# Edge-masked graph multi-head attention with layer norm, stacked projections and residual

A Trainium2 kernel in Tile, and a series of changes to it. Each change is traced through the code, then its result is given.

The kernel normalises `x`, applies a ReLU, and streams 56 weight chunks through `raw` and `whl` tiles split into high and low planes, so that three matmuls per product keep close to fp32 accuracy. Edge weights are scattered into DRAM tables and selected into the mask `ma`, while `scan_sum`, `bound_max` and `bound` derive power-of-two scales for the float16 planes. A step loop over 48 softmax tiles then interleaves `do_S`, `do_ttr`, `do_exp`, the normalisation, the transposes and `av_mm` with matmuls that the generators `fill_qk` and `fill_o` issue by credit. Tiles rotate through the slots of their tag, each slot being reused only once every reader of its earlier tile is done, and generated semaphores order the engines. The output projection is added to the residual in `res` and stored.

## The inputs

The reference program's inputs, by name, type and shape:

~~~text
x: float32 [384, 1024]
src: int32 [6528]
dst: int32 [6528]
edge_type_5: int32 [6528]
L0_gnn_edge_type_weights: float32 [4]
L0_gnn_wq: float32 [1024, 1024]
L0_gnn_bq: float32 [1024]
L0_gnn_wk: float32 [1024, 1024]
L0_gnn_bk: float32 [1024]
L0_gnn_wv: float32 [1024, 1024]
L0_gnn_bv: float32 [1024]
L0_gnn_wiq: float32 [1024, 1024]
L0_gnn_biq: float32 [1024]
L0_gnn_wik: float32 [1024, 1024]
L0_gnn_bik: float32 [1024]
L0_gnn_wiv: float32 [1024, 1024]
L0_gnn_biv: float32 [1024]
L0_gnn_wo: float32 [1024, 1024]
L0_gnn_bo: float32 [1024]
~~~

## The kernel

This version passes the check below.

~~~python
from contextlib import ExitStack
import concourse.bass as bass
import concourse.tile as tile
from concourse import mybir
from concourse.masks import make_identity
from concourse._compat import with_exitstack
F32 = mybir.dt.float32
F32R = mybir.dt.float32r
I32 = mybir.dt.int32
F16 = mybir.dt.float16
PSC = 32768.0
BF16 = mybir.dt.bfloat16
AF = mybir.ActivationFunctionType
OP = mybir.AluOpType
AX = mybir.AxisListType
N, D, NT, KT, NP = 384, 1024, 3, 8, 8
E = 6528
EC = E // 128
CELLS = N * N
EPS = 1e-5
@with_exitstack
def gnn_kernel(ctx: ExitStack, tc: tile.TileContext, x, edges, erows, etw, wq, wk, wv, wiq, wik, wiv, wo,
               bcol, bo, out):
    nc = tc.nc
    const = ctx.enter_context(tc.tile_pool(name="const", bufs=1))
    big = ctx.enter_context(tc.tile_pool(name="big", bufs=1))
    wpool = ctx.enter_context(tc.tile_pool(name="wpool", bufs=4))
    work = ctx.enter_context(tc.tile_pool(name="work", bufs=2))
    psum = ctx.enter_context(tc.tile_pool(name="psum", bufs=2, space=bass.MemoryType.PSUM))
    dram = ctx.enter_context(tc.tile_pool(name="dram", bufs=1, space=bass.MemoryType.DRAM))
    ctx.enter_context(tc.manual_schedule())
    EB = 6
    NTAB, RNG = 3, EC // 3
    JI = [0, 1, 3, 5, 8, 11, 14, RNG]
    WARM = (24,2,0)
    DETECTS = (0, 3, 6, 2, 2, 2, 4, 4, 4, 2, 2, 2, 2, 2, 2, 2)
    def bank(tag):
        return psum.tile([128, 512], F32, tag=tag, name=tag, bufs={"g": 3, "s": 3}.get(tag, 1))
    def gtile(tag):
        return big.tile([128, 2, KT, N], F32R, tag=tag, name=tag)
    chunks = [("v", m) for m in range(8)] + [("q", m) for m in range(8)]
    chunks += [("iv", k) for k in range(8)] + [("k", m) for m in range(8)]
    for p in range(8):
        chunks += [("iq", p), ("ik", p)]
    chunks += [("o", k) for k in range(8)]
    W = {"v": wv, "q": wq, "k": wk, "iq": wiq, "ik": wik, "iv": wiv, "o": wo}
    raw, whl = {}, {}
    NCH = len(chunks)
    def load(w):
        if w >= NCH:
            return
        n, m = chunks[w]
        raw[w] = wpool.tile([128, D], F32, tag="raw", name="raw", bufs=4)
        nc.sync.dma_start(raw[w], W[n][m])
    def weight_scale(w):
        return {"iv": u_iv, "iq": u_iq, "o": u_o}.get(chunks[w][0])
    def split_hi(w, dst=None, dve=False):
        if w >= NCH:
            return
        if dst is None:
            t = wpool.tile([128, 2, D], F32R, tag="whl", name="whl", bufs=4)
            dst = t.rearrange("p a n -> p (a n)")
        sc = weight_scale(w)
        if sc is not None:
            dst = dst.bitcast(F16)
        whl[w] = dst[:, 0:D], dst[:, D:2 * D]
        hi = whl[w][0]
        if sc is not None:
            if dve:
                nc.vector.tensor_scalar(hi, raw[w], sc, None, op0=OP.mult)
            else:
                nc.scalar.activation(hi, raw[w], AF.Copy, scale=sc)
        elif dve:
            nc.vector.tensor_copy(hi, raw[w])
        else:
            nc.scalar.activation(hi, raw[w], AF.Copy)
    def split_lo(w, eng=None):
        if w < NCH:
            hi, lo = whl[w]
            sc = weight_scale(w)
            if sc is not None:
                nc.vector.scalar_tensor_tensor(lo, raw[w], sc, hi, op0=OP.mult, op1=OP.subtract)
            else:
                (eng or nc.vector).tensor_tensor(lo, raw[w], hi.bitcast(F32), OP.subtract)
    scan = big.tile([128, 3, D], F32, tag="g4", name="scan")
    SCANS = [("iv", i + 3, 1) for i in range(8)] + [("iq", i + 13, 1) for i in range(8)]
    SCANS += [("ik", at, 2) for at in (21, 22, 25, 26, 27, 28, 29, 30)] + [("o", i + 31, 1) for i in range(8)]
    def scan_buf(i):
        return scan[:, i % 3, :] if i < 16 else qF3[:, (i - 16) % 3, :]
    def scan_load(w):
        for i, (n, at, _) in enumerate(SCANS):
            if at == w:
                nc.sync.dma_start(scan_buf(i), W[n][i % 8])
    def scan_sum(w):
        for i, (n, at, r) in enumerate(SCANS):
            if at + 2 == w:
                x = scan_buf(i)
                nc.scalar.activation(x, x, AF.Square if n in ("iq", "ik") else AF.Abs,
                                     accum_out=l1[:, r, i % 8:i % 8 + 1])
    def exponent(t):
        nc.vector.tensor_scalar(t.bitcast(I32), t.bitcast(I32), 0x7F800000, None, op0=OP.bitwise_and)
    def power(t, u, src):
        nc.vector.tensor_reduce(t, src, axis=AX.X, op=OP.max)
        exponent(t)
        nc.vector.tensor_scalar(t, t, 2.0 ** -40, 2.0 ** -14, op0=OP.max, op1=OP.mult)
        nc.vector.reciprocal(u, t)
    def root_power(t, u, src):
        nc.vector.tensor_reduce(t, src, axis=AX.X, op=OP.add)
        nc.vector.tensor_scalar(t.bitcast(I32), t.bitcast(I32), 1, 0x7F800000, op0=OP.logical_shift_right,
                                op1=OP.bitwise_and)
        nc.vector.tensor_scalar(t, t, 2.0 ** -104, 2.0 ** 50, op0=OP.max, op1=OP.mult)
        nc.vector.reciprocal(u, t)
    def bound_of(w):
        return {8: (0, t_v, u_v, 0), 13: (1, t_iv, u_iv, 0), 16: (0, t_q, u_q, 1), 23: (1, t_iq, u_iq, 1),
                32: (0, t_k, u_k, 1), 33: (2, t_ik, u_ik, 1), 42: (1, t_o, u_o, 0)}.get(w)
    def bound_max(w):
        if bound_of(w):
            i, t, _, sq = bound_of(w)
            nc.vector.tensor_reduce(t, l1[:, i, :], axis=AX.X, op=OP.add if sq else OP.max)
    def bound(w):
        _, t, u, sq = bound_of(w)
        ps = bank("g")
        nc.tensor.transpose(ps[:, :128], t.to_broadcast([128, 128]), ident)
        (root_power if sq else power)(t, u, ps[:, :128])
    def bias_max():
        nc.vector.tensor_reduce(bmax, bc[:, 24:40].rearrange("p (a b) -> p a b", a=2), axis=AX.X, op=OP.max,
                                apply_absolute_value=True)
        ps = bank("g")
        for i in range(2):
            nc.tensor.transpose(ps[:, i * 128:i * 128 + 128], bmax[:, i:i + 1].to_broadcast([128, 128]), ident)
        nc.vector.tensor_reduce(bmax, ps[:, 0:256].rearrange("p (a b) -> p a b", a=2), axis=AX.X, op=OP.max)
    def score_scale(i, t, u, ta, tb, bias):
        nc.vector.scalar_tensor_tensor(t, ta, 2.0 ** 29, tb, op0=OP.mult, op1=OP.mult)
        nc.vector.tensor_tensor(t, t, bmax[:, i:i + 1], OP.add)
        exponent(t)
        nc.vector.tensor_scalar(t, t, 2.0 ** -14, 2.0 ** -50, op0=OP.mult, op1=OP.max)
        nc.vector.reciprocal(u, t)
        nc.vector.tensor_scalar(bias, bc[:, 24 + 8 * i:32 + 8 * i], u, None, op0=OP.mult)
    def split(w, lo_eng=None, dst=None, hi_dve=False):
        split_hi(w, dst, hi_dve)
        split_lo(w, lo_eng)
    G3 = gtile("g3")
    xall = G3.bitcast(F32).rearrange("p a k n -> p (a k n)")
    xt = [xall[:, t * D:(t + 1) * D] for t in range(NT)]
    xn = [xall[:, (NT + t) * D:(NT + t + 1) * D] for t in range(NT)]
    ert = work.tile([128, N], F32, tag="e", name="er", bufs=EB)
    er = ert[:, :2 * EC].bitcast(I32)
    for t in range(NT):
        nc.sync.dma_start(xt[t], x[t * 128:(t + 1) * 128, :])
    nc.sync.dma_start(er, erows)
    load(0)
    ed = const.tile([128, 3 * EC], I32, name="ed")
    nc.sync.dma_start(ed, edges)
    load(1)
    bc = const.tile([128, 48], F32, name="bc")
    nc.sync.dma_start(bc, bcol)
    ew = const.tile([128, 4], F32, name="ew")
    nc.sync.dma_start(ew, etw.partition_broadcast(128))
    ident = const.tile([128, 128], F32, name="ident")
    make_identity(nc, ident)
    upper = const.tile([128, 128], F32, name="upper")
    small = const.tile([128, 76], F32, name="small")
    epsc, sq, dump = (small[:, c:c + 1] for c in range(3))
    w8, vmax = small[:, 4:16], small[:, 16:24]
    t_v, u_v, t_iv, u_iv, t_v2, u_v2, t_o, u_o, t_sum, u_sum, t_out = (small[:, c:c + 1] for c in range(24, 35))
    bias_ao, bias_q, bias_k, bmax = small[:, 40:48], small[:, 48:56], small[:, 56:64], small[:, 64:66]
    t_q, u_q, t_iq, u_iq, u_c = (small[:, c:c + 1] for c in range(35, 40))
    neg_c, t_k, u_k, t_ik, u_ik, t_q2, u_q2, t_k2, u_k2, sc_q = (small[:, c:c + 1] for c in range(66, 76))
    l1 = const.tile([128, 3, 8], F32, name="l1")
    nc.vector.memset(epsc, EPS / 4)
    nc.scalar.activation(sq, epsc, AF.Sqrt)
    edge = const.tile([128, 4, EC], F32, name="edge")
    key, cnt, val = (edge[:, c, :] for c in range(3))
    idx = edge[:, 3, :].bitcast(I32)
    tmpe = ed.bitcast(F32).rearrange("p (a c) -> p a c", a=3)
    tabs = [dram.tile([CELLS + 128, 1], F32, name=f"tab{g}") for g in range(NTAB)]
    ma = const.tile([128, NT, N], F32, name="ma")
    krow = dram.tile([EC, 128], F32, name="krow")
    zero = work.tile([128, N], F32, tag="e", name="zero", bufs=EB)
    mbt = {}
    def mask_consts():
        nc.gpsimd.memset(upper, 1.0)
        nc.gpsimd.affine_select(upper, upper, pattern=[[1, 128]], compare_op=OP.is_gt, fill=0.0, base=0,
                                channel_multiplier=-1)
        nc.gpsimd.iota(dump.bitcast(I32), pattern=[[0, 1]], base=CELLS, channel_multiplier=1)
        nc.gpsimd.tensor_copy(w8[:, 8:9], dump.bitcast(I32))
        nc.gpsimd.memset(zero, 0.0)
    def mask_fill():
        nc.gpsimd.memset(ma, -3.0e38)
        for j in range(NT):
            nc.gpsimd.tensor_scalar(ma[:, j, j * 128:(j + 1) * 128], ident, 3.0e38, -3.0e38, op0=OP.mult, op1=OP.add)
    def table_clear(g):
        nc.sync.dma_start(tabs[g][:CELLS, :].rearrange("(j p m) o -> p j (m o)", p=128, m=N),
                          zero[:, None, :].to_broadcast([128, NT, N]))
    def mask_floats():
        nc.gpsimd.tensor_copy(ed.bitcast(F32), ed)
    def mask_keys():
        nc.gpsimd.tensor_scalar(tmpe[:, 0, :], tmpe[:, 0, :], float(N), None, op0=OP.mult)
        nc.gpsimd.tensor_tensor(key, tmpe[:, 0, :], tmpe[:, 1, :], OP.add)
    def softplus_a():
        nc.vector.tensor_scalar(w8[:, 0:4], ew, 0.0, None, op0=OP.max)
        nc.vector.scalar_tensor_tensor(w8[:, 4:8], ew, -1.0, ew, op0=OP.mult, op1=OP.min)
    def softplus_b():
        nc.scalar.activation(w8[:, 4:8], w8[:, 4:8], AF.Exp)
        nc.scalar.activation(w8[:, 4:8], w8[:, 4:8], AF.Ln, bias=1.0)
        nc.scalar.activation(sq, epsc, AF.Exp)
    def softplus_c():
        nc.vector.tensor_tensor(w8[:, 4:8], w8[:, 4:8], w8[:, 0:4], OP.add)
        nc.vector.tensor_scalar(w8[:, 4:8], w8[:, 4:8], 8.0, 1.0e-37, op0=OP.mult, op1=OP.max)
    def mask_values():
        t, ty = tmpe[:, 0, :], tmpe[:, 2, :]
        nc.gpsimd.tensor_scalar(val, ty, 0.0, w8[:, 7:8], op0=OP.is_equal, op1=OP.mult)
        for i in range(4):
            nc.gpsimd.tensor_scalar(t, ty, float(i + 1), w8[:, 4 + i:5 + i], op0=OP.is_equal, op1=OP.mult)
            nc.gpsimd.tensor_tensor(val, val, t, OP.add)
    krt = work.tile([128, N], F32, tag="e", name="kr", bufs=EB)
    kf = ert[:, :2 * EC]
    def key_rows():
        nc.gpsimd.tensor_copy(kf, er)
        nc.gpsimd.tensor_scalar(kf[:, :EC], kf[:, :EC], float(N), None, op0=OP.mult)
        nc.gpsimd.tensor_tensor(krt[:, :EC], kf[:, :EC], kf[:, EC:], OP.add)
        nc.sync.dma_start(krow.rearrange("c j -> (c j)").rearrange("(p e) -> p e", p=128), krt[:, :EC])
    rows = {}
    PA = 6
    sc_order = [r * RNG + j for j in range(RNG) for r in range(NTAB)]
    def parts(g):
        return [(r * RNG + g * PA, min(r * RNG + (g + 1) * PA, (r + 1) * RNG)) for r in range(NTAB)]
    krv = {}
    def key_load(g, s):
        if s == 0:
            t = work.tile([128, 2, NT, N], F32, tag="pt", name="rows")
            krv[g] = t.rearrange("p a k n -> p (a k n)")
        c0, c1 = parts(g)[s]
        dst = krv[g][:, s * PA * 128:(s * PA + c1 - c0) * 128]
        for c in range(c0, c1):
            rows[c] = krv[g][:, (s * PA + c - c0) * 128:(s * PA + c - c0 + 1) * 128]
        nc.sync.dma_start(dst, krow[c0:c1, :].rearrange("c j -> (c j)").partition_broadcast(128))
    def mask_base():
        for j in range(NT):
            d = work.tile([128, N], F32, tag="e", name="d", bufs=EB)
            nc.gpsimd.tensor_tensor(d[:, :128], ident, w8[:, 7:8].to_broadcast([128, 128]), OP.mult)
            blk = ma[:, j, j * 128:(j + 1) * 128]
            nc.gpsimd.tensor_tensor(blk, blk, d[:, :128], OP.add)
    def mask_detect(c):
        junk = work.tile([128, 128], mybir.dt.bfloat16, tag="junk", name="junk", bufs=2)
        nc.vector.scalar_tensor_tensor(junk, rows[c], key[:, c:c + 1], upper,
                                       op0=OP.is_equal, op1=OP.mult, accum_out=cnt[:, c:c + 1])
    def mask_index(j0, j1):
        k, n, i, t0 = (a.rearrange("p (r j) -> p r j", r=NTAB)[:, :, j0:j1] for a in (key, cnt, idx, tmpe[:, 0, :]))
        nc.vector.scalar_tensor_tensor(t0, n, 2.0 * CELLS, k, op0=OP.mult, op1=OP.add)
        nc.vector.tensor_scalar(i, t0, w8[:, 8:9], None, op0=OP.min)
    def mask_scatter(i):
        c = sc_order[i]
        nc.gpsimd.indirect_dma_start(out=tabs[c // RNG],
                                     out_offset=bass.IndirectOffsetOnAxis(ap=idx[:, c:c + 1], axis=0),
                                     in_=val[:, c:c + 1], in_offset=None)
    def mask_load(g):
        assert nsc[0] == EC
        if g % 2 == 0:
            mbt["t"] = work.tile([128, 2, NT, N], F32, tag="pt", name="mbs")
        mbt[g] = mbt["t"][:, g % 2, :, :]
        nc.gpsimd.dma_start(mbt[g], tabs[g][:CELLS, :].rearrange("(j p m) o -> p j (m o)", p=128, m=N))
    def mask_select(g):
        nc.vector.copy_predicated(ma, mbt[g].bitcast(I32), mbt[g])
    hT = gtile("g1")
    lnt = work.tile([128, N], F32, tag="e", name="lnt", bufs=EB)
    var, negm, root, vq, inv, rstd = (lnt[:, c:c + NT] for c in (4, 8, 12, 16, 20, 24))
    var = lnt[:, 1:2 * NT:2]
    rrow = work.tile([128, N], F32, tag="qp", name="rrow")
    def ln_bn(t, h):
        nc.vector.bn_stats(lnt[:, 30 + 12 * t + 6 * h:36 + 12 * t + 6 * h], xt[t][:, h * 512:(h + 1) * 512])
    def ln_mean(t):
        nc.vector.bn_aggr(lnt[:, 2 * t:2 * t + 2],
                          lnt[:, 30 + 12 * t:42 + 12 * t].rearrange("p (a b) -> p a b", a=2))
        if t < 2:
            nc.scalar.mul(negm[:, t:t + 1], lnt[:, 2 * t:2 * t + 1], -1.0)
    def ln_root():
        nc.scalar.activation(root, var, AF.Sqrt, bias=epsc, scale=0.25)
        nc.scalar.activation(vq, var, AF.Identity, bias=epsc, scale=0.25)
    def ln_rstd():
        nc.vector.reciprocal(inv, root)
        nc.vector.tensor_tensor(inv, inv, vq, OP.mult)
        nc.vector.tensor_tensor(root, root, inv, OP.add)
        nc.vector.reciprocal(rstd, root)
    def ln_row():
        ps = bank("t")
        for t in range(NT):
            nc.tensor.transpose(ps[:, t * 128:(t + 1) * 128], rstd[:, t:t + 1].to_broadcast([128, 128]), ident)
        nc.scalar.activation(rrow, ps[:, :N], AF.Copy)
    def ln_sub(t, c0, c1, eng):
        src, dst = xt[t][:, c0:c1], xn[t][:, c0:c1]
        if eng is nc.scalar:
            nc.scalar.activation(dst, src, AF.Identity, bias=negm[:, t:t + 1])
        elif eng is nc.gpsimd:
            nc.gpsimd.tensor_tensor(dst, src, lnt[:, 2 * t:2 * t + 1].to_broadcast([128, c1 - c0]), OP.subtract)
        else:
            nc.vector.tensor_scalar(dst, src, lnt[:, 2 * t:2 * t + 1], None, op0=OP.subtract)
    def ln_transpose(t):
        pss = []
        for half in range(2):
            ps = bank(("ss", "st", "ga")[t][half])
            for j in range(4):
                k = half * 4 + j
                nc.tensor.transpose(ps[:, j * 128:(j + 1) * 128], xn[t][:, k * 128:(k + 1) * 128], ident)
            pss.append(ps)
        return pss
    def ln_hi(t, half, ps, eng=None):
        hi = hT[:, 0, half * 4:half * 4 + 4, t * 128:(t + 1) * 128]
        if eng is None:
            nc.scalar.activation(hi, ps.rearrange("p (k n) -> p k n", k=4), AF.Relu)
        else:
            eng.tensor_scalar(hi, ps.rearrange("p (k n) -> p k n", k=4), 0.0, None, op0=OP.max)
    def ln_lo(t, half, ps):
        hi = hT[:, 0, half * 4:half * 4 + 4, t * 128:(t + 1) * 128]
        lo = hT[:, 1, half * 4:half * 4 + 4, t * 128:(t + 1) * 128]
        nc.vector.scalar_tensor_tensor(lo, ps.rearrange("p (k n) -> p k n", k=4), 0.0, hi.bitcast(F32),
                                       op0=OP.max, op1=OP.subtract)
    def warm(n):
        for i in range(n):
            ps = bank("g")
            nc.tensor.transpose(ps[:, :128], ident, ident)
    mask_consts()
    warm(WARM[0])
    ln_bn(0, 0)
    ln_bn(0, 1)
    ln_mean(0)
    ln_sub(0, 0, 512, nc.scalar)
    ln_sub(0, 512, D, nc.gpsimd)
    p0 = ln_transpose(0)
    warm(WARM[1])
    ln_bn(1, 0)
    ln_bn(1, 1)
    ln_mean(1)
    ln_sub(1, 0, 512, nc.scalar)
    ln_sub(1, 512, D, nc.gpsimd)
    ln_hi(0, 0, p0[0])
    ln_hi(0, 1, p0[1])
    key_rows()
    load(2)
    load(3)
    for s in range(NTAB):
        key_load(0, s)
    ln_bn(2, 0)
    ln_bn(2, 1)
    ln_mean(2)
    ln_sub(2, 0, 512, nc.vector)
    ln_sub(2, 512, D, nc.vector)
    p1 = ln_transpose(1)
    warm(WARM[2])
    ln_hi(1, 0, p1[0])
    ln_hi(1, 1, p1[1])
    p2 = ln_transpose(2)
    t0 = wpool.tile([128, 2, D], F32R, tag="whl", name="whl", bufs=4)
    whl[0] = (t0[:, 0, :], t0[:, 1, :])
    nc.vector.tensor_copy(t0[:, 0, 0:512], raw[0][:, 0:512])
    nc.scalar.activation(t0[:, 0, 512:D], raw[0][:, 512:D], AF.Copy)
    for c in (slice(0, 512), slice(512, D)):
        nc.gpsimd.tensor_tensor(t0[:, 1, c], raw[0][:, c], t0[:, 0, c].bitcast(F32), OP.subtract)
    load(4)
    ln_hi(2, 0, p2[0], nc.vector)
    ln_hi(2, 1, p2[1])
    ln_root()
    ln_lo(0, 0, p0[0])
    ln_lo(1, 0, p1[0])
    ln_lo(2, 0, p2[0])
    ln_lo(0, 1, p0[1])
    ln_lo(1, 1, p1[1])
    ln_lo(2, 1, p2[1])
    ln_rstd()
    softplus_a()
    mask_floats()
    split(1, nc.gpsimd)
    split_hi(2)
    softplus_b()
    mask_keys()
    def mm3(ps, lhi, llo, rhi, rlo, first, last):
        nc.tensor.matmul(ps, lhi, rhi, start=first, stop=False)
        nc.tensor.matmul(ps, lhi, rlo, start=False, stop=False)
        nc.tensor.matmul(ps, llo, rhi, start=False, stop=last)
    def colmm(ps, w, src, k):
        hi, lo = whl[w]
        mm3(ps[:, :N], hi[:, k * 128:(k + 1) * 128], lo[:, k * 128:(k + 1) * 128],
            src[:, 0, k, :], src[:, 1, k, :], k == 0, k == KT - 1)
    def evac_row(ps, m, hi, lo, bias):
        f = work.tile([128, N], F32, tag="e", name="f", bufs=EB)
        nc.vector.tensor_tensor(f, ps[:, :N], rrow, OP.mult)
        nc.scalar.activation(hi, f, AF.Identity, bias=bias)
        nc.scalar.activation(lo, hi.bitcast(F32), AF.Square, accum_out=l1[:, 0, m:m + 1])
        post.append(lambda: nc.vector.scalar_tensor_tensor(lo, f, bias, hi.bitcast(F32), op0=OP.add, op1=OP.subtract))
    def evac_f(ps, dst, m, bias):
        f = work.tile([128, N], F32, tag="e", name="f", bufs=EB)
        nc.vector.tensor_tensor(f, ps[:, :N], rrow, OP.mult)
        nc.scalar.activation(dst[:, m, :], f, AF.Identity, bias=bias)
        nc.scalar.activation(f, dst[:, m, :], AF.Square if dst is qF else AF.Abs, accum_out=l1[:, 0, m:m + 1])
    def planes_of(k, dst, src, u):
        if 0 <= k < KT:
            nc.scalar.activation(dst[:, 0, k, :], src[:, k, :], AF.Copy, scale=u)
            post.append(lambda: nc.vector.scalar_tensor_tensor(dst[:, 1, k, :], src[:, k, :], u, dst[:, 0, k, :],
                                                               op0=OP.mult, op1=OP.subtract))
    w = 0
    pend, post = [], []
    def flush(last=False):
        while pend:
            pend.pop(0)()
        while last and post:
            post.pop(0)()
    def slot_head(w):
        if w > 0:
            split_hi(w + 2)
        planes_of(w - 9, vT, vF, u_v)
        if w > 16:
            planes_of(w - 17, qT, qF, u_q)
        if w != 1:
            flush()
        scan_sum(w)
        bound_max(w)
        split_lo(w + 2)
        while post:
            post.pop(0)()
        load(w + 5)
        scan_load(w)
    def bounds(w):
        if bound_of(w):
            bound(w)
        if w == 10:
            bias_max()
        if w == 23:
            score_scale(0, t_q2, u_q2, t_q, t_iq, bias_q)
            nc.vector.scalar_tensor_tensor(sc_q, t_q, t_iq, u_q2, op0=OP.mult, op1=OP.mult)
        if w == 33:
            score_scale(1, t_k2, u_k2, t_k, t_ik, bias_k)
            nc.vector.tensor_tensor(u_c, u_q2, u_k2, OP.mult)
            nc.vector.scalar_tensor_tensor(neg_c, t_q2, -0.125, t_k2, op0=OP.mult, op1=OP.mult)
        if w == 42:
            nc.vector.tensor_tensor(t_out, t_out, t_o, OP.mult)
    def proj(src, dst, bidx, extra=None):
        nonlocal w
        for m in range(8):
            slot_head(w)
            ps = bank("g")
            if w == 0:
                al = (0, N)
                for a, b, ks, (n0, n1) in ((0, 0, range(KT), (0, 256)), (0, 0, range(KT), (256, N)),
                                           (1, 0, range(4), al), (0, 1, range(4), al), (1, 0, range(4, KT), al),
                                           (0, 1, range(4, KT), al)):
                    for k in ks:
                        nc.tensor.matmul(ps[:, n0:n1], whl[0][a][:, k * 128:(k + 1) * 128], src[:, b, k, n0:n1],
                                         start=(a == b == k == n0 == 0), stop=(b == 1 and k == KT - 1))
            else:
                for k in range(KT):
                    colmm(ps, w, src, k)
                    if w == 1 and k == 3:
                        ln_row()
                        flush()
                    if k == 6:
                        bounds(w)
                    if w == 26 and k == 3:
                        v2_scale()
            if bidx != 1:
                pend.append(lambda ps=ps, m=m: evac_f(ps, dst, m, bc[:, bidx * 8 + m:bidx * 8 + m + 1]))
            else:
                pend.append(lambda ps=ps, m=m: evac_row(ps, m, dst[:, 0, m, :], dst[:, 1, m, :],
                                                        bc[:, bidx * 8 + m:bidx * 8 + m + 1]))
            if extra:
                extra(m)
            w += 1
    def extra_v(m):
        detect(m)
    def detect(s):
        if s == 0:
            softplus_c()
            mask_values()
        if s < NTAB:
            table_clear(s)
        if 3 <= s < 6:
            key_load(1, s - 3)
        if 9 <= s < 12:
            key_load(2, s - 9)
        detects(DETECTS[s])
        if s >= 3:
            scatters(2)
        residual(s - 8)
    res = big.tile([128, NT, D], F32, tag="g5", name="res")
    xb = [res[:, t, :] for t in range(NT)]
    bob = {}
    def residual(k):
        if k == 0:
            t = work.tile([128, 2, 2, N], F32R, tag="ks", name="bot")
            bob["b"] = t.bitcast(F32).rearrange("p a k n -> p (a k n)")[:, 0:D]
            nc.sync.dma_start(bob["b"], bo.partition_broadcast(128))
        if 1 <= k < 4:
            nc.sync.dma_start(xb[k - 1], x[(k - 1) * 128:k * 128, :])
    def residual_add(i):
        y = res[:, i // 2, i % 2 * 512:i % 2 * 512 + 512]
        nc.gpsimd.tensor_tensor(y, y, bob["b"][:, i % 2 * 512:i % 2 * 512 + 512], OP.add)
    nde = [0]
    def detects(n):
        for i in range(nde[0], min(EC, nde[0] + n)):
            mask_detect(sc_order[i])
            if i + 1 == NTAB * JI[1]:
                mask_index(JI.pop(0), JI[0])
            nde[0] = i + 1
    def extra_q(m):
        if m == 5:
            mask_fill()
        detect(8 + m)
    nsc = [0]
    def scatters(n):
        for _ in range(n):
            if nsc[0] < EC:
                mask_scatter(nsc[0])
                nsc[0] += 1
    def staged(tag):
        g = gtile(tag).rearrange("p a k n -> p (a k n)")
        f = g.bitcast(F32)[:, 0:KT * N]
        return f, f.rearrange("p (k n) -> p k n", k=KT), \
            g.bitcast(F16)[:, 2 * KT * N:].rearrange("p (a k n) -> p a k n", a=2, k=KT)
    qF = None
    _, vF, vT = staged("g2")
    proj(hT, vF, 2, extra_v)
    f, qF, qT = staged("g3")
    qF3 = f.rearrange("p (c n) -> p c n", c=3)
    proj(hT, qF, 0, extra_q)
    accs = [bank("ssstag"[i]) for i in range(6)]
    for k in range(8):
        slot_head(w)
        hi, lo = whl[w]
        for t in range(NT):
            for h in range(2):
                mm3(accs[t * 2 + h], vT[:, 0, k, t * 128:(t + 1) * 128], vT[:, 1, k, t * 128:(t + 1) * 128],
                    hi[:, h * 512:(h + 1) * 512], lo[:, h * 512:(h + 1) * 512], k == 0, k == KT - 1)
        bounds(w)
        detects(2)
        scatters(2)
        if k == 0:
            mask_base()
        w += 1
    vhl = None
    def v2_early():
        tv = work.tile([128, 512], F32, tag="aof", name="tv")
        nc.scalar.activation(tv, accs[5], AF.Copy)
        accs[5] = tv
    def v2_max(i):
        nc.vector.tensor_reduce(vmax[:, i:i + 1], accs[i], axis=AX.X, op=OP.max, apply_absolute_value=True)
    def v2_top():
        nc.vector.tensor_tensor(u_sum, u_v, u_iv, OP.mult)
        nc.vector.tensor_tensor(t_sum, t_v, t_iv, OP.mult)
        nc.vector.tensor_scalar(bias_ao, bc[:, 40:48], u_sum, None, op0=OP.mult)
        nc.vector.tensor_reduce(vmax[:, 6:7], bias_ao, axis=AX.X, op=OP.max, apply_absolute_value=True)
        nc.vector.tensor_reduce(t_v2, vmax[:, 0:7], axis=AX.X, op=OP.max)
    def v2_scale():
        ps = bank("g")
        nc.tensor.transpose(ps[:, :128], t_v2.to_broadcast([128, 128]), ident)
        power(t_v2, u_v2, ps[:, :128])
        nc.vector.tensor_scalar(bias_ao, bias_ao, u_v2, 0.5, op0=OP.mult, op1=OP.mult)
        nc.vector.scalar_tensor_tensor(t_out, t_v2, 2.0, t_sum, op0=OP.mult, op1=OP.mult)
    def mask_scale():
        for j in range(NT):
            nc.vector.tensor_scalar(ma[:, j, :], ma[:, j, :], u_c, -3.0e38, op0=OP.mult, op1=OP.max)
    def v2_evac(i):
        t, h = divmod(i, 2)
        hi, lo = (vhl[:, t, h * 8:h * 8 + 8, s, :] for s in range(2))
        a = accs[i].rearrange("p (a b) -> p a b", a=8)
        nc.scalar.activation(hi, a, AF.Copy, scale=u_v2)
        post.append(lambda: nc.vector.scalar_tensor_tensor(lo, a, u_v2, hi, op0=OP.mult, op1=OP.subtract))
    def extra_k(m):
        nonlocal vhl
        if m == 1:
            vhl = big.tile([128, NT, 2 * NP, 2, 64], F16, tag="g4", name="vhl")
        if m == 0:
            pend.extend((lambda i=i: v2_max(i)) for i in (3, 4))
            pend.append(v2_top)
        if m >= 2:
            pend.append(lambda: v2_evac((5, 0, 1, 2, 3, 4)[m - 2]))
        scatters(2)
        if m >= 5:
            mask_load(m - 5)
        if m >= 2:
            residual_add(m - 2)
    v2_early()
    for i in (5, 0, 1, 2):
        v2_max(i)
    kT = gtile("g2")
    proj(hT, kT, 1, extra_k)
    flush(True)
    ao = gtile("g1").bitcast(F16).rearrange("p a k n -> p (a k n)")[:, :2 * KT * N]
    ao = ao.rearrange("p (a k n) -> p a k n", a=2, k=KT)
    qk = {}
    gps = {}
    def qk_done(w):
        n, p = chunks[w]
        f = work.tile([128, 512], F32, tag="aof", name="f")[:, :N]
        pl = qk[n, p] = work.tile([128, 2, N], F16, tag="qp" if n == "iq" else "kp", name=n)
        sc, b = (sc_q, bias_q) if n == "iq" else (u_k2, bias_k)
        nc.scalar.activation(f, gps[w][:, :N], AF.Identity, scale=sc, bias=b[:, p:p + 1])
        nc.vector.tensor_copy(pl[:, 0, :], f)
        nc.gpsimd.tensor_tensor(pl[:, 1, :], f, pl[:, 0, :], OP.subtract)
    tasks, later = [], []
    def run_later():
        todo = later[:]
        later.clear()
        for f in todo:
            f()
    def run_tasks():
        while tasks:
            tasks.pop(0)()
    def qk_head(w):
        if pendq:
            pendq.pop(0)()
        if 0 < w - W0 < NTAB:
            mask_select(w - W0)
        split_hi(w + 2)
        eng = nc.gpsimd if (w + 2) % 2 == PAR else None
        if w + 2 >= WO:
            later.append(lambda: later.append(lambda: split_lo(w + 2)))
        elif eng is None and now[0] >= 0:
            later.append(lambda: split_lo(w + 2))
        else:
            split_lo(w + 2, eng)
        load(w + 5)
        scan_load(w)
        scan_sum(w)
        if w == W0:
            mask_select(0)
        if w == W0 + NTAB - 1:
            mask_scale()
        bound_max(w)
    def fill_qk():
        nonlocal w
        for p in range(8):
            for n in ("iq", "ik"):
                tasks.append(lambda w=w: qk_head(w))
                if now[0] < 0:
                    run_tasks()
                gps[w] = bank("g")
                src = qT if n == "iq" else kT
                for k in range(KT):
                    colmm(gps[w], w, src, k)
                    if k == 5:
                        bounds(w)
                    yield 3
                pendq.append(lambda w=w: qk_done(w))
                w += 1
        tasks.append(lambda: pendq.pop(0)())
    pendq = []
    W0 = 32
    WO = NCH - 8
    DT = (0, 1)
    PRE, STEP, UNIT = 72, 2.03, 0.1675
    WSTEPS = (35, 37, 41, 44, 47, 51)
    PAR, ODVE = 1, ()
    otile = {}
    oacc = {}
    KH = 4
    def wo_prep(k):
        dst = None
        if k == 4:
            otile[0] = gtile("g3").rearrange("p a k n -> p (a k n)")
        if 4 <= k < 7:
            g, b = otile[0], (k - 4) * 2048
            dst = g[:, b:b + 2048]
        split_hi(WO + k, dst, k in ODVE)
        later.append(lambda: later.append(lambda: split_lo(WO + k)))
        load(WO + k + 3)
    def omm(t, h, k, c=(0, 512)):
        hi, lo = (a[:, h * 512 + c[0]:h * 512 + c[1]] for a in whl[WO + k])
        mm3(oacc[t, h][:, c[0]:c[1]], ao[:, 0, k, t * 128:(t + 1) * 128], ao[:, 1, k, t * 128:(t + 1) * 128],
            hi, lo, k in (0, KH), k in (KH - 1, KT - 1))
    OT = [(0, 0), (0, 1), (1, 0), (1, 1), (2, 0), (2, 1)]
    OREADY = 18
    now = [-1]
    wready = [0, 0] + [99] * 6
    def ysum(a, c=(0, 512)):
        t, h = OT[a]
        y = xb[t][:, h * 512 + c[0]:h * 512 + c[1]]
        nc.vector.scalar_tensor_tensor(y, oacc[t, h][:, c[0]:c[1]], t_out, y, op0=OP.mult, op1=OP.add)
        return y
    ysums = []
    def flush_y(n=6):
        for _ in range(min(n, len(ysums))):
            ysum(ysums.pop(0))
    def fill_o():
        first = [(a, k) for c in (0, 2) for a in range(3) for k in (c, c + 1)]
        first += [(a, k) for a in range(3, 6) for k in range(KH)]
        for a, k in first:
            while now[0] < wready[k] or now[0] < 6 * k + OREADY:
                yield 0
            if k == 0:
                oacc[OT[a]] = bank("g")
            omm(*OT[a], k)
            if k == KH - 1:
                ysums.append(a)
            yield 4
        bank_step = (0, 0, 0, 49, 50)
        todo = [(a, k) for k in range(KH, 7) for a in (0, 1, 3, 4, 2)]
        while todo:
            ready = [q for q in todo if now[0] >= max(6 * q[1] + OREADY, wready[q[1]], bank_step[q[0]])]
            if not ready:
                yield 0
                continue
            a, k = ready[0]
            todo.remove(ready[0])
            if k == KH:
                oacc[OT[a]] = bank("gggss"[a])
            omm(*OT[a], k)
            yield 4
    st_ps, es, sts, tps, avs, aof = {}, {}, {}, {}, {}, {}
    S = 48
    def tile_of(i):
        p, r = divmod(i, 6)
        t, o = divmod(r, 2)
        return p, t, o
    TERMS = ((0, 0), (1, 0), (0, 1))
    def do_S(i):
        p, t, _ = tile_of(i)
        q, k = qk["iq", p], qk["ik", p]
        pair = [bank("s") for _ in range(2)]
        for j, (a, b) in enumerate(TERMS):
            for o in range(2):
                r = slice(o * 64, o * 64 + 64)
                nc.tensor.matmul(pair[o][:, :N], q[r, a, t * 128:(t + 1) * 128], k[r, b, :], start=(j == 0), stop=(j == 2))
        st_ps[i], st_ps[i + 1] = pair
    def do_ttr(i):
        t = tile_of(i)[1]
        e = es[i] = work.tile([128, N], F32, tag="e", name="e", bufs=EB)
        s = sts[i] = work.tile([128, 4], F32, tag="s", name="s", bufs=10)
        nc.vector.tensor_tensor_reduce(e, st_ps.pop(i)[:, :N], ma[:, t, :], neg_c, 3.0e38, OP.add, OP.min, s[:, 0:1])
    def do_exp(i):
        s = sts[i]
        nc.scalar.activation(es[i], es[i], AF.Exp, bias=s[:, 0:1], scale=-1.0, accum_out=s[:, 1:2])
    ptv = []
    def pt_setup():
        for _ in range(2):
            f = work.tile([128, 2, NT, N], F32, tag="pt", name="pt").rearrange("p a k n -> p (a k n)").bitcast(F16)
            ptv.extend(f[:, j * 6 * N:(j + 1) * 6 * N].rearrange("p (c n) -> p c n", c=6) for j in range(2))
    def do_norm(i):
        s = sts[i]
        nc.vector.reciprocal(s[:, 2:3], s[:, 1:2])
        if tile_of(i)[1] in DT:
            nc.vector.tensor_scalar(s[:, 2:3], s[:, 2:3], PSC, None, op0=OP.mult)
        else:
            nc.gpsimd.tensor_tensor(es[i], es[i], s[:, 2:3].to_broadcast([128, N]), OP.mult)
    planes = {}
    def do_high(i):
        planes[i] = work.tile([128, 2, N], F16, tag="pl", name="pl", bufs=4)
        nc.scalar.activation(planes[i][:, 0, :], es[i], AF.Copy, scale=sts[i][:, 2:3])
    def do_low(i):
        pl = planes[i]
        nc.vector.scalar_tensor_tensor(pl[:, 1, :], es.pop(i), sts[i][:, 2:3], pl[:, 0, :], op0=OP.mult, op1=OP.subtract)
    def pt_of(i):
        p, t, o = tile_of(i)
        return ptv[(2 * p + o) % 4], slice(t * 128, t * 128 + 128)
    def do_turn(i):
        pt, c = pt_of(i)
        nc.sync.dma_start_transpose(pt[:, :, c], planes.pop(i).rearrange("p a n -> p (a n)"))
    def turn_mm(i):
        ps = tps[i] = bank("t")
        for k in range(3):
            nc.tensor.transpose(ps[:, k * 128:(k + 1) * 128], es[i][:, k * 128:(k + 1) * 128], ident)
    def do_pt(i):
        pt, c = pt_of(i)
        hi, lo = (pt[:, s * 3:s * 3 + 3, c] for s in range(2))
        pv = tps.pop(i)[:, :N].rearrange("p (k n) -> p k n", k=3)
        nc.scalar.activation(hi, pv, AF.Copy, scale=PSC)
        later.append(lambda: nc.vector.scalar_tensor_tensor(lo, pv, PSC, hi, op0=OP.mult, op1=OP.subtract))
    def av_mm(p):
        ps = avs[p] = bank("a")
        for k in range(3):
            for j, (sv, sp) in enumerate(TERMS):
                for o in range(2):
                    h = 2 * p + o
                    nc.tensor.matmul(ps[o * 64:o * 64 + 64, :N], vhl[:, k, h, sv, :], ptv[h % 4][:, 3 * sp + k, :],
                                     start=(k == 0 and j == 0), stop=(k == 2 and j == 2))
    def do_ao(p):
        f = aof[p] = work.tile([128, 512], F32, tag="aof", name="aof")[:, :N]
        nc.scalar.activation(f, avs.pop(p)[:, :N], AF.Identity, scale=0.5 / PSC, bias=bias_ao[:, p:p + 1])
    def do_aos(p):
        nc.scalar.activation(ao[:, 0, p, :], aof[p], AF.Copy)
        nc.gpsimd.tensor_tensor(ao[:, 1, p, :], aof[p], ao[:, 0, p, :], OP.subtract)
    gens = [fill_qk(), fill_o()]
    credit = [0.0]
    def fill(n):
        credit[0] += n
        while credit[0] > 0 and gens:
            try:
                c = next(gens[0])
            except StopIteration:
                gens.pop(0)
                continue
            if c == 0:
                credit[0] = 0.0
                return
            credit[0] -= c
    fill(PRE)
    pt_setup()
    wp = 2
    t_at = {i + (5 if i < S - 2 else 4): i for i in range(S) if tile_of(i)[1] not in DT}
    a_at = {6 * p + 13 if p < 7 else 54: p for p in range(8)}
    for i in range(S + 12):
        now[0] = i
        scores = i < S and i % 2 == 0
        r = (STEP - 0.62 * scores - 0.33 * (i in t_at) - 1.6 * (i in a_at)) / UNIT
        fill(r / 2)
        if scores:
            do_S(i)
        fill(r / 2)
        if 0 <= i - 1 < S:
            do_ttr(i - 1)
        run_later()
        if 0 <= i - 4 < S and tile_of(i - 4)[1] in DT:
            do_low(i - 4)
        if 0 <= i - 2 < S:
            do_exp(i - 2)
        if 0 <= i - 3 < S:
            do_norm(i - 3)
            if tile_of(i - 3)[1] in DT:
                do_high(i - 3)
        if i in t_at:
            turn_mm(t_at[i])
        if i in a_at:
            av_mm(a_at[i])
        if i - 1 in t_at:
            do_pt(t_at[i - 1])
        if i - 1 in a_at:
            do_ao(a_at[i - 1])
        if i - 2 in a_at:
            do_aos(a_at[i - 2])
        run_tasks()
        if 0 <= i - 4 < S and tile_of(i - 4)[1] in DT:
            do_turn(i - 4)
        if i in WSTEPS:
            wo_prep(wp)
            wready[wp] = i + 3
            wp += 1
        flush_y()
    while gens:
        now[0] = 999
        fill(999)
    flush_y()
    def finish(a, c=(0, 512)):
        t, h = OT[a]
        y = ysum(a, c)
        nc.sync.dma_start(out[t * 128:(t + 1) * 128, h * 512 + c[0]:h * 512 + c[1]], y)
    for a in range(5):
        omm(*OT[a], 7)
        finish(a)
    for c in ((0, 256), (256, 512)):
        oacc[OT[5]] = bank("t" if c[0] else "a")
        for k in range(KH, 8):
            omm(*OT[5], k, c)
        finish(5, c)
def kernel(x, src, dst, edge_type_5, L0_gnn_edge_type_weights, L0_gnn_wq, L0_gnn_bq, L0_gnn_wk, L0_gnn_bk,
           L0_gnn_wv, L0_gnn_bv, L0_gnn_wiq, L0_gnn_biq, L0_gnn_wik, L0_gnn_bik, L0_gnn_wiv, L0_gnn_biv,
           L0_gnn_wo, L0_gnn_bo):
    import numpy as np
    import concourse.bacc as bacc
    from concourse.bass_utils import run_bass_kernel_spmd
    def rows(w):
        return np.ascontiguousarray(np.asarray(w).reshape(8, 128, 8, 128).transpose(0, 3, 2, 1)).reshape(8, 128, 1024)
    def cols(w):
        return np.ascontiguousarray(np.asarray(w).T).reshape(8, 128, 1024)
    ins = {
        "x": np.asarray(x),
        "edges": np.ascontiguousarray(np.concatenate(
            [np.asarray(a).reshape(EC, 128).T for a in (src, dst, edge_type_5)], axis=1)),
        "erows": np.ascontiguousarray(np.concatenate([np.asarray(a).reshape(128, EC) for a in (src, dst)], axis=1)),
        "etw": np.asarray(L0_gnn_edge_type_weights),
        "wq": rows(L0_gnn_wq), "wk": rows(L0_gnn_wk), "wv": rows(L0_gnn_wv),
        "wiq": rows(L0_gnn_wiq), "wik": rows(L0_gnn_wik),
        "wiv": cols(L0_gnn_wiv), "wo": cols(L0_gnn_wo),
        "bcol": np.ascontiguousarray(np.concatenate(
            [np.asarray(b).reshape(8, 128).T for b in (L0_gnn_bq, L0_gnn_bk, L0_gnn_bv, L0_gnn_biq, L0_gnn_bik, L0_gnn_biv)],
            axis=1)),
        "bo": np.asarray(L0_gnn_bo),
    }
    nc = bacc.Bacc("TRN2", target_bir_lowering=False, num_devices=1)
    arrays, args = {}, []
    for name, a in ins.items():
        arrays[f"in_{name}_dram"] = a
        args.append(nc.dram_tensor(f"in_{name}_dram", a.shape, mybir.dt.from_np(a.dtype), kind="ExternalInput").ap())
    args.append(nc.dram_tensor("out_0_dram", (N, D), F32, kind="ExternalOutput").ap())
    with tile.TileContext(nc) as tc:
        gnn_kernel(tc, *args)
    r = run_bass_kernel_spmd(nc, [arrays], core_ids=[0])
    return r.results[0]["out_0_dram"]
~~~

## The check

Each version is built for the chip and then run in the instruction-level simulator with its race detector on. The run must end, and the outputs must be finite and agree with the reference within bounds. A version can fail by a data race (a PSUM bank conflict among them), a semaphore race, a deadlock, NaN or inf, wrong values, a read of memory that it has not written, or a refusal by the build. The simulator fills memory that was never written with NaN and refuses most reads of bytes that still belong to an earlier tile. Tile gives a tile its slot at its first write; tiles of one tag take their slots in the order in which the code first writes them, while other ready work may be reordered; a deadlock over slots is found when the kernel is built.

## Change 1, to the kernel above

~~~diff
--- before.py
+++ after.py
@@ -646,7 +646,7 @@
     W0 = 32
     WO = NCH - 8
     DT = (0, 1)
-    PRE, STEP, UNIT = 72, 2.03, 0.1675
+    PRE, STEP, UNIT = 76, 2.03, 0.1675
     WSTEPS = (35, 37, 41, 44, 47, 51)
     PAR, ODVE = 1, ()
     otile = {}
~~~

This change raises `PRE` from 72 to 76, so `fill(PRE)` issues a little more of the `fill_qk` work before the step loop begins. Two things are to be checked: whether every `qk_done` that takes a recycled `qp` or `kp` slot leaves the `do_S` calls still reading that slot able to proceed, and whether `bound_max(42)` in `qk_head` is issued before `bounds(42)` in `fill_qk`.

`fill` advances `fill_qk` ceil(credit/3) times, eight per chunk, so 76 issues chunks 32 to 34 and two products of chunk 35. Tag `qp` has two slots: the plane of pair p+2 takes that of pair p, last read by `do_S(6p+4)`. Adding up `r`, `qk_done` for `iq` p+2 is issued at the end of step 4 for p=0 and of step 6p+3 for p=1 to 5; for `ik` it always follows `do_S(6p+4)`.

In the early case the vector copy into `pl` waits for `do_S(6p+4)`. That call needs planes already written and `s` banks freed by `do_ttr(6p+1)` and `do_ttr(6p+2)`, issued before the copy. The products still in front of it on TensorE belong to chunk 37+2p, split two heads earlier. Nothing it needs stands behind the copy, so no circle forms.

Advance 81 queues `qk_head(42)` once loop credit passes 164, in step 17, and that step's `run_tasks()` issues `bound_max(42)`. Advance 86, with `bounds(42)`, needs credit above 179: the sum is 178.4 after step 19, so it falls in step 20.

Verdict: it passes the check.

Result: the version passed the check.

## Change 2, to the kernel above

~~~diff
--- before.py
+++ after.py
@@ -485,8 +485,7 @@
     bob = {}
     def residual(k):
         if k == 0:
-            t = work.tile([128, 2, 2, N], F32R, tag="ks", name="bot")
-            bob["b"] = t.bitcast(F32).rearrange("p a k n -> p (a k n)")[:, 0:D]
+            bob["b"] = work.tile([128, D], F32, tag="bot", name="bot", bufs=1)
             nc.sync.dma_start(bob["b"], bo.partition_broadcast(128))
         if 1 <= k < 4:
             nc.sync.dma_start(xb[k - 1], x[(k - 1) * 128:k * 128, :])
~~~

This change gives the broadcast output bias its own single-buffered F32 tile under tag `bot`, in place of a bitcast view of an F32R tile under tag `ks`. Two things are to be checked: whether the new tile covers every column that `residual_add` reads from `bob["b"]`, and whether the `work` pool with tag `bot` in place of `ks` fits in SBUF.

`residual_add(i)` reads `bob["b"][:, i % 2 * 512:i % 2 * 512 + 512]`, which is columns 0 to 511 or 512 to 1023. The new tile is `[128, D]` with `D` = 1024 in F32, and the one DMA from `bo.partition_broadcast(128)` writes all 1024 columns of every partition. It is issued from `residual(0)`, at chunk 8; the first `residual_add` comes from `extra_k(2)`, at chunk 26. No other tile carries tag `bot`, so its single slot is never handed on, and every read finds the bias.

Tag `ks` held two slots of 2 × 2 × 384 × 4 = 6144 bytes, 12 KiB per partition, and no other tile used it. Tag `bot` takes 4096 bytes once. `work` is then `e` 9, `pt` 18, `pl` 6, `qp` and `kp` 3 each, `aof` 4, `bot` 4, and `junk` and `s` below 1, about 47.8 KiB. With `big` 96, `wpool` 48 and `const` about 7.5, that is some 199 of the roughly 208 KiB usable by the Trainium skill's SBUF page.

Verdict: it passes the check.

Result: the version passed the check.

## Change 3, on top of change 2

~~~diff
--- before.py
+++ after.py
@@ -29,7 +29,7 @@
     psum = ctx.enter_context(tc.tile_pool(name="psum", bufs=2, space=bass.MemoryType.PSUM))
     dram = ctx.enter_context(tc.tile_pool(name="dram", bufs=1, space=bass.MemoryType.DRAM))
     ctx.enter_context(tc.manual_schedule())
-    EB = 6
+    EB = 8
     NTAB, RNG = 3, EC // 3
     JI = [0, 1, 3, 5, 8, 11, 14, RNG]
     WARM = (24,2,0)
@@ -112,7 +112,7 @@
         nc.vector.reciprocal(u, t)
     def bound_of(w):
         return {8: (0, t_v, u_v, 0), 13: (1, t_iv, u_iv, 0), 16: (0, t_q, u_q, 1), 23: (1, t_iq, u_iq, 1),
-                32: (0, t_k, u_k, 1), 33: (2, t_ik, u_ik, 1), 42: (1, t_o, u_o, 0)}.get(w)
+                32: (0, t_k, u_k, 1), 33: (2, t_ik, u_ik, 1), 44: (1, t_o, u_o, 0)}.get(w)
     def bound_max(w):
         if bound_of(w):
             i, t, _, sq = bound_of(w)
@@ -431,7 +431,7 @@
             score_scale(1, t_k2, u_k2, t_k, t_ik, bias_k)
             nc.vector.tensor_tensor(u_c, u_q2, u_k2, OP.mult)
             nc.vector.scalar_tensor_tensor(neg_c, t_q2, -0.125, t_k2, op0=OP.mult, op1=OP.mult)
-        if w == 42:
+        if w == 44:
             nc.vector.tensor_tensor(t_out, t_out, t_o, OP.mult)
     def proj(src, dst, bidx, extra=None):
         nonlocal w
@@ -644,7 +644,8 @@
     pendq = []
     W0 = 32
     WO = NCH - 8
-    DT = (0, 1)
+    DT, RAW = (0, 1), (0, 1)
+    PB = 6
     PRE, STEP, UNIT = 72, 2.03, 0.1675
     WSTEPS = (35, 37, 41, 44, 47, 51)
     PAR, ODVE = 1, ()
@@ -720,32 +721,43 @@
                 nc.tensor.matmul(pair[o][:, :N], q[r, a, t * 128:(t + 1) * 128], k[r, b, :], start=(j == 0), stop=(j == 2))
         st_ps[i], st_ps[i + 1] = pair
     def do_ttr(i):
-        t = tile_of(i)[1]
+        t, o = tile_of(i)[1:]
         e = es[i] = work.tile([128, N], F32, tag="e", name="e", bufs=EB)
-        s = sts[i] = work.tile([128, 4], F32, tag="s", name="s", bufs=10)
-        nc.vector.tensor_tensor_reduce(e, st_ps.pop(i)[:, :N], ma[:, t, :], neg_c, 3.0e38, OP.add, OP.min, s[:, 0:1])
+        if o == 0:
+            sts[i] = sts[i + 1] = work.tile([128, 6], F32, tag="s", name="s", bufs=6)
+        nc.vector.tensor_tensor_reduce(e, st_ps.pop(i)[:, :N], ma[:, t, :], neg_c, 3.0e38, OP.add, OP.min,
+                                       sts[i][:, o:o + 1])
     def do_exp(i):
-        s = sts[i]
-        nc.scalar.activation(es[i], es[i], AF.Exp, bias=s[:, 0:1], scale=-1.0, accum_out=s[:, 1:2])
+        s, o = sts[i], i % 2
+        nc.scalar.activation(es[i], es[i], AF.Exp, bias=s[:, o:o + 1], scale=-1.0, accum_out=s[:, 2 + o:3 + o])
     ptv = []
     def pt_setup():
         for _ in range(2):
             f = work.tile([128, 2, NT, N], F32, tag="pt", name="pt").rearrange("p a k n -> p (a k n)").bitcast(F16)
             ptv.extend(f[:, j * 6 * N:(j + 1) * 6 * N].rearrange("p (c n) -> p c n", c=6) for j in range(2))
+    def factor(i):
+        return sts[i][:, 4 + i % 2:5 + i % 2]
     def do_norm(i):
         s = sts[i]
-        nc.vector.reciprocal(s[:, 2:3], s[:, 1:2])
-        if tile_of(i)[1] in DT:
-            nc.vector.tensor_scalar(s[:, 2:3], s[:, 2:3], PSC, None, op0=OP.mult)
-        else:
-            nc.gpsimd.tensor_tensor(es[i], es[i], s[:, 2:3].to_broadcast([128, N]), OP.mult)
+        nc.vector.reciprocal(s[:, 4:6], s[:, 2:4])
+        nc.vector.tensor_scalar(s[:, 4:6], s[:, 4:6], PSC, None, op0=OP.mult)
+        if tile_of(i)[1] not in RAW:
+            for j in (i, i + 1):
+                nc.gpsimd.tensor_tensor(es[j], es[j], factor(j).to_broadcast([128, N]), OP.mult)
     planes = {}
     def do_high(i):
-        planes[i] = work.tile([128, 2, N], F16, tag="pl", name="pl", bufs=4)
-        nc.scalar.activation(planes[i][:, 0, :], es[i], AF.Copy, scale=sts[i][:, 2:3])
+        planes[i] = work.tile([128, 2, N], F16, tag="pl", name="pl", bufs=PB)
+        hi = planes[i][:, 0, :]
+        if tile_of(i)[1] in RAW:
+            nc.scalar.activation(hi, es[i], AF.Copy, scale=factor(i))
+        else:
+            nc.vector.tensor_copy(hi, es[i])
     def do_low(i):
-        pl = planes[i]
-        nc.vector.scalar_tensor_tensor(pl[:, 1, :], es.pop(i), sts[i][:, 2:3], pl[:, 0, :], op0=OP.mult, op1=OP.subtract)
+        hi, lo = (planes[i][:, s, :] for s in range(2))
+        if tile_of(i)[1] in RAW:
+            nc.vector.scalar_tensor_tensor(lo, es.pop(i), factor(i), hi, op0=OP.mult, op1=OP.subtract)
+        else:
+            nc.gpsimd.tensor_tensor(lo, es.pop(i), hi, OP.subtract)
     def pt_of(i):
         p, t, o = tile_of(i)
         return ptv[(2 * p + o) % 4], slice(t * 128, t * 128 + 128)
@@ -760,8 +772,8 @@
         pt, c = pt_of(i)
         hi, lo = (pt[:, s * 3:s * 3 + 3, c] for s in range(2))
         pv = tps.pop(i)[:, :N].rearrange("p (k n) -> p k n", k=3)
-        nc.scalar.activation(hi, pv, AF.Copy, scale=PSC)
-        later.append(lambda: nc.vector.scalar_tensor_tensor(lo, pv, PSC, hi, op0=OP.mult, op1=OP.subtract))
+        nc.scalar.activation(hi, pv, AF.Copy)
+        later.append(lambda: nc.vector.tensor_tensor(lo, pv, hi, OP.subtract))
     def av_mm(p):
         ps = avs[p] = bank("a")
         for k in range(3):
@@ -774,7 +786,7 @@
         f = aof[p] = work.tile([128, 512], F32, tag="aof", name="aof")[:, :N]
         nc.scalar.activation(f, avs.pop(p)[:, :N], AF.Identity, scale=0.5 / PSC, bias=bias_ao[:, p:p + 1])
     def do_aos(p):
-        nc.scalar.activation(ao[:, 0, p, :], aof[p], AF.Copy)
+        nc.vector.tensor_copy(ao[:, 0, p, :], aof[p])
         nc.gpsimd.tensor_tensor(ao[:, 1, p, :], aof[p], ao[:, 0, p, :], OP.subtract)
     gens = [fill_qk(), fill_o()]
     credit = [0.0]
@@ -795,6 +807,7 @@
     wp = 2
     t_at = {i + (5 if i < S - 2 else 4): i for i in range(S) if tile_of(i)[1] not in DT}
     a_at = {6 * p + 13 if p < 7 else 54: p for p in range(8)}
+    HL = ((4, (True, do_high)), (5, (False, do_high)), (5, (True, do_low)), (6, (False, do_low)), (6, (True, do_turn)), (7, (False, do_turn)))
     for i in range(S + 12):
         now[0] = i
         scores = i < S and i % 2 == 0
@@ -806,14 +819,13 @@
         if 0 <= i - 1 < S:
             do_ttr(i - 1)
         run_later()
-        if 0 <= i - 4 < S and tile_of(i - 4)[1] in DT:
-            do_low(i - 4)
         if 0 <= i - 2 < S:
             do_exp(i - 2)
-        if 0 <= i - 3 < S:
-            do_norm(i - 3)
-            if tile_of(i - 3)[1] in DT:
-                do_high(i - 3)
+        if 0 <= i - 4 < S and i % 2 == 0:
+            do_norm(i - 4)
+        for j, f in HL:
+            if 0 <= i - j < S and tile_of(i - j)[1] in DT and (tile_of(i - j)[1] in RAW) == f[0]:
+                f[1](i - j)
         if i in t_at:
             turn_mm(t_at[i])
         if i in a_at:
@@ -825,8 +837,6 @@
         if i - 2 in a_at:
             do_aos(a_at[i - 2])
         run_tasks()
-        if 0 <= i - 4 < S and tile_of(i - 4)[1] in DT:
-            do_turn(i - 4)
         if i in WSTEPS:
             wo_prep(wp)
             wready[wp] = i + 3
~~~

This change processes softmax tiles in pairs sharing one `s` tile, folds `PSC` into both factors, reschedules `do_high`, `do_low` and `do_turn` through `HL`, enlarges `EB` and `pl`, and moves the `t_o` bound to 44. Two things are to be checked: whether the `e` and `pl` slots fit SBUF and cover their tiles' lifetimes, and whether both `do_exp` sums precede each `do_norm`.

Per partition `e` takes 8 × 1536 bytes and `pl` 6 × 1536, 12 and 9 KiB. With `pt` 18, `qp` and `kp` 3 each, `aof` and `bot` 4 each, and under 1 for `junk` and `s`, `work` needs about 53.7 KiB. `big` 96, `wpool` 48 and `const` about 7.5 leave more than that of the roughly 208 KiB on the Trainium skill's SBUF page. Tile i of `e` is written in step i+1 and last read by `do_low` or `turn_mm` no later than i+5, so five are live against eight slots. A `planes` tile runs from `do_high` at i+4 to `do_turn` at i+6; its slot's next tile is at least eight indices on, first written at i+12 or later.

For even i, `do_exp` fills columns 2 and 3 of the shared `s` in steps i+2 and i+3, and `do_norm(i)` comes in step i+4, ahead of the `HL` loop and `turn_mm`. The moved bound also holds: `bound_max(44)` ends step 24, `bounds(44)` falls in step 26, and `split_hi(48)` first uses `u_o` in step 30.

Verdict: it passes the check.

Result: the version passed the check.

## Change 4, on top of change 3

~~~diff
--- before.py
+++ after.py
@@ -84,7 +84,7 @@
                 (eng or nc.vector).tensor_tensor(lo, raw[w], hi.bitcast(F32), OP.subtract)
     scan = big.tile([128, 3, D], F32, tag="g4", name="scan")
     SCANS = [("iv", i + 3, 1) for i in range(8)] + [("iq", i + 13, 1) for i in range(8)]
-    SCANS += [("ik", at, 2) for at in (21, 22, 25, 26, 27, 28, 29, 30)] + [("o", i + 31, 1) for i in range(8)]
+    SCANS += [("ik", at, 2) for at in (21, 22, 25, 26, 27, 28, 29, 30)] + [("o", at, 1) for at in (31, 32, 34, 35, 37, 38, 40, 41)]
     def scan_buf(i):
         return scan[:, i % 3, :] if i < 16 else qF3[:, (i - 16) % 3, :]
     def scan_load(w):
~~~

This change spreads the eight `o` entries of `SCANS` over load positions 31 to 41 instead of 31 to 38. Two things are to be checked: whether every `o` column of `l1` is written by `scan_sum` before `bound_max(44)` reduces it, and whether each `scan_load` into a `qF3` third is issued after the `scan_sum` of that third's previous contents.

`scan_sum(w)` handles the entry with `at + 2 == w`, so the eight `o` sums fall in heads 33, 34, 36, 37, 39, 40, 42 and 43. They write columns 0 to 7 of `l1[:, 1, :]`, since `i % 8` runs 0 to 7 for entries 24 to 31. The heads are queued in chunk order, and `bound_max(44)` is the last line of head 44. All eight columns are written in front of that reduction, and `t_o` covers the whole matrix.

The thirds go by `(i - 16) % 3`: entries 24 to 31 use 2, 0, 1, 2, 0, 1, 2, 0. Their loads are issued at 31, 32, 34, 35, 37, 38, 40 and 41. The previous entry of each third is three lower, and its sum is issued at 30, 31, 32, 33, 34, 36, 37 and 39 respectively. Each of these heads is strictly earlier than the load that overwrites the third, so the load is traced after the read and waits for it. No sum mixes two blocks.

Verdict: it passes the check.

Result: the version passed the check.

## Change 5, to the kernel above

~~~diff
--- before.py
+++ after.py
@@ -742,7 +742,7 @@
             nc.gpsimd.tensor_tensor(es[i], es[i], s[:, 2:3].to_broadcast([128, N]), OP.mult)
     planes = {}
     def do_high(i):
-        planes[i] = work.tile([128, 2, N], F16, tag="pl", name="pl", bufs=4)
+        planes[i] = work.tile([128, 2, N], F16, tag="pl", name="pl", bufs=5)
         nc.scalar.activation(planes[i][:, 0, :], es[i], AF.Copy, scale=sts[i][:, 2:3])
     def do_low(i):
         pl = planes[i]
~~~

This change raises the buffer count of tag `pl`, which holds the `planes` tiles, from four to five. Two things are to be checked: whether each `planes` tile keeps its slot from `do_high` until `do_turn` has read it, and whether the `work` pool with a fifth `pl` slot still fits in SBUF beside the other pools.

`do_high(i)` writes a `planes` tile in step i+3, `do_low(i)` completes it in step i+4, and `do_turn(i)` reads it at the end of that step. Four of every six tiles use tag `pl`, so with five slots the tile that reuses a slot is at least seven indices later. Its `do_high` comes in step i+10 at the earliest, at least six steps after the transpose was issued. The lifetimes hold.

One `pl` slot is 2 × 384 × 2 = 1536 bytes per partition, so five take 7.5 KiB. The rest of `work` is `e` 9, `pt` 18, `ks` 12, `qp` and `kp` 3 each, `aof` 4, `junk` 0.5, and `s` ten padded slots of 32 bytes, about 0.31. The sum is 57.31 KiB.

`big` holds three 24 KiB tags and two of 12, 96 KiB; `wpool` holds 16 for `raw` and 32 for `whl`; `const` nearly 7.5. The Trainium skill's SBUF page gives about 208 KiB usable, which leaves about 56.5 for `work`. The pool is some 0.8 KiB too large and cannot be placed.

Verdict: the build refuses it.

Result: the version was refused by the build.

~~~text
ValueError: Not enough space for pool "work" with 57.3125 kb per partition, max_allocated=0 in MemoryType.SB. There was 56.28125 kb per partition left
  Pool allocated at kernel.py:28
  line 883, in kernel: gnn_kernel(tc, *args)
~~~

## Change 6, on top of change 2

~~~diff
--- before.py
+++ after.py
@@ -84,7 +84,7 @@
                 (eng or nc.vector).tensor_tensor(lo, raw[w], hi.bitcast(F32), OP.subtract)
     scan = big.tile([128, 3, D], F32, tag="g4", name="scan")
     SCANS = [("iv", i + 3, 1) for i in range(8)] + [("iq", i + 13, 1) for i in range(8)]
-    SCANS += [("ik", at, 2) for at in (21, 22, 25, 26, 27, 28, 29, 30)] + [("o", i + 31, 1) for i in range(8)]
+    SCANS += [("ik", at, 2) for at in (21, 22, 25, 26, 27, 28, 29, 30)] + [("o", at, 1) for at in (31, 32, 34, 35, 37, 38, 40, 41)]
     def scan_buf(i):
         return scan[:, i % 3, :] if i < 16 else qF3[:, (i - 16) % 3, :]
     def scan_load(w):
@@ -645,7 +645,7 @@
     W0 = 32
     WO = NCH - 8
     DT = (0, 1)
-    PRE, STEP, UNIT = 72, 2.03, 0.1675
+    PRE, STEP, UNIT = 76, 2.03, 0.1675
     WSTEPS = (35, 37, 41, 44, 47, 51)
     PAR, ODVE = 1, ()
     otile = {}
~~~

This change spreads the `o` entries of `SCANS` over load positions 31 to 41 and raises `PRE` from 72 to 76. Two things are to be checked: whether `t_o` and `u_o` are valid scales given the `l1` columns present when `bound_max(42)` runs, and whether each `qk_done` taking a recycled `qp` slot lets the `do_S` calls still reading it proceed.

Each head runs `scan_sum(w)` before `bound_max(w)`. The `o` sums now fall in heads 33, 34, 36, 37, 39, 40, 42 and 43, so `bound_max(42)` finds `wo` sums in columns 0 to 6; column 7 holds the `iq` square sum written in `slot_head(22)`, so nothing is unwritten. `power` reduces the maximum to 2^e times 2^-14, and `t_out` multiplies that power of two back exactly. Float16 overflows only for a last-block weight of about 4·2^e or more, at least about twice the largest of the seven blocks' sums of 1024 absolute weights. The bound no longer covers the last block of `wo`, but weights of one scale stay finite.

With 76, `qk_done` for `iq` p+2 ends step 4 for p=0 and step 6p+3 for p=1 to 5, where its copy waits for `do_S(6p+4)`, the last reader of the slot. That call waits for `do_ttr(6p+1)` and `do_ttr(6p+2)`, issued before the copy, and for products of chunk 37+2p, split two heads earlier. Every `ik` copy follows `do_S(6p+4)`. No wait points back.

Verdict: it passes the check.

Result: the version passed the check.

## Change 7, to the kernel above

~~~diff
--- before.py
+++ after.py
@@ -537,7 +537,7 @@
         w += 1
     vhl = None
     def v2_early():
-        tv = work.tile([128, 512], F32, tag="aof", name="tv")
+        tv = work.tile([128, 512], F32, tag="nat", name="tv")
         nc.scalar.activation(tv, accs[5], AF.Copy)
         accs[5] = tv
     def v2_max(i):
~~~

This change moves the `tv` tile of `v2_early` from tag `aof` to a new tag `nat` in the `work` pool. Two things are to be checked: whether the `aof` tiles of `qk_done` and `do_ao` still get their slots in a workable order without `tv`, and whether the slots that tag `nat` adds fit in SBUF beside everything else.

Without `tv`, tag `aof` serves only `f` in `qk_done` and in `do_ao`. Each `qk_done` writes `f` and issues both its reads in the same call; each `do_ao(p)` tile is read by `do_aos(p)` one step later. Two slots are enough for that order, and no reader of one waits for a later tile of the tag.

Tag `nat` names no `bufs`, so it takes the pool's default from `tc.tile_pool(name="work", bufs=2)`: two slots of 512 × 4 = 2048 bytes, 4 KiB per partition for one tile. `aof` keeps its own 4 KiB, because `f` in `qk_done` and the tile in `do_ao` are still 512 wide. The pool becomes `e` 9, `pt` 18, `ks` 12, `pl` 6, `qp` and `kp` 3 each, `aof` 4, `nat` 4, `junk` 0.5 and `s` 0.31, which is 59.81 KiB.

About 208 KiB is usable. `big` takes 96, `wpool` 48 and `const` nearly 7.5, leaving about 56.5. `work` is over that by more than 3 KiB and cannot be placed.

Verdict: the build refuses it.

Result: the version was refused by the build.

~~~text
ValueError: Not enough space for pool "work" with 59.8125 kb per partition, max_allocated=0 in MemoryType.SB. There was 56.28125 kb per partition left
  Pool allocated at kernel.py:28
  line 883, in kernel: gnn_kernel(tc, *args)
~~~
